# A change to a kernel

A Trainium2 kernel in raw Bass for eight cores. Each change is traced through the code before it is run; then its result is given, and at the end why.

## The inputs

From the reference program:

~~~python
kernel_name = 'mk_conv_seq_d1_conv_nchw256_8d740e'
_drawn_inputs = setup_inputs
def setup_inputs(seed: int = 0):
    np.random.seed(seed)
    _w = jnp.asarray
    def _rec_inputs():
        import jax
        import jax.numpy as jnp
        _gk = jax.random.key(seed)
        x = -0.0002091 + 1 * jax.random.normal(jax.random.fold_in(_gk, 1), (32, 256, 56, 56), jnp.float32)
        return x
    x = _rec_inputs()
    def _L0_conv_setup():
        import jax, jax.numpy as jnp
        import numpy as np
        B, C, H, W = (32, 256, 56, 56)
        WS = 7
        NH = 4
        DH = 64
        CMID = 256
        EPS = 1e-05
        def _depthwise(x, w):
            return jax.lax.conv_general_dilated(x, w, window_strides=(1, 1), padding='SAME', feature_group_count=x.shape[1], dimension_numbers=('NCHW', 'OIHW', 'NCHW'))
        key = jax.random.key(seed)
        ks = jax.random.split(key, 12)
        return {'x': jax.random.normal(ks[0], (B, C, H, W), jnp.float32), 'bn_gamma': jnp.ones((C,), jnp.float32), 'bn_beta': jnp.zeros((C,), jnp.float32), 'bn_mean': jnp.zeros((C,), jnp.float32), 'bn_var': jnp.ones((C,), jnp.float32), 'w_qk': jax.random.normal(ks[1], (2 * C, C), jnp.float32) * 0.05, 'w_v': jax.random.normal(ks[2], (CMID, C), jnp.float32) * 0.05, 'w_conv3': jax.random.normal(ks[3], (CMID, 1, 3, 3), jnp.float32) * 0.1, 'w_conv5': jax.random.normal(ks[4], (CMID, 1, 5, 5), jnp.float32) * 0.1, 'w_conv7': jax.random.normal(ks[5], (CMID, 1, 7, 7), jnp.float32) * 0.1, 'attn_w': jax.random.uniform(ks[6], (1, CMID, 1, 1), jnp.float32), 'c3_w': jax.random.uniform(ks[7], (1, CMID, 1, 1), jnp.float32), 'c5_w': jax.random.uniform(ks[8], (1, CMID, 1, 1), jnp.float32), 'c7_w': jax.random.uniform(ks[9], (1, CMID, 1, 1), jnp.float32), 'w_proj': jax.random.normal(ks[10], (C, CMID), jnp.float32) * 0.05}
    _L0_conv_all = _L0_conv_setup()
    _L0_conv_in = {k: v for k, v in _L0_conv_all.items() if k in ('bn_gamma', 'bn_beta', 'bn_mean', 'bn_var', 'w_qk', 'w_v', 'w_conv3', 'w_conv5', 'w_conv7', 'attn_w', 'c3_w', 'c5_w', 'c7_w', 'w_proj', )}
    del _L0_conv_all
    return {
        "x": x,
        "L0_conv_bn_gamma": _L0_conv_in["bn_gamma"],
        "L0_conv_bn_beta": _L0_conv_in["bn_beta"],
        "L0_conv_bn_mean": _L0_conv_in["bn_mean"],
        "L0_conv_bn_var": _L0_conv_in["bn_var"],
        "L0_conv_w_qk": _L0_conv_in["w_qk"],
        "L0_conv_w_v": _L0_conv_in["w_v"],
        "L0_conv_w_conv3": _L0_conv_in["w_conv3"],
        "L0_conv_w_conv5": _L0_conv_in["w_conv5"],
        "L0_conv_w_conv7": _L0_conv_in["w_conv7"],
        "L0_conv_attn_w": _L0_conv_in["attn_w"],
        "L0_conv_c3_w": _L0_conv_in["c3_w"],
        "L0_conv_c5_w": _L0_conv_in["c5_w"],
        "L0_conv_c7_w": _L0_conv_in["c7_w"],
        "L0_conv_w_proj": _L0_conv_in["w_proj"],
    }
def setup_inputs(seed=0):
    import zlib
    import numpy as np
    out = dict(_drawn_inputs(seed))
    spreads = {'L0_conv_bn_gamma': (1.0, 0.2),
     'L0_conv_bn_beta': (0.0, 0.1),
     'L0_conv_bn_mean': (0.0, 0.1),
     'L0_conv_bn_var': (1.0, 0.2)}
    factors = {}
    for name, (base, spread) in spreads.items():
        noise = np.random.default_rng([zlib.crc32(name.encode()), seed]).standard_normal(out[name].shape)
        drawn = base * np.exp(spread * noise) if base else spread * noise
        out[name] = jnp.asarray(drawn.astype(out[name].dtype))
    for name, factor in factors.items():
        out[name] = (out[name] * factor).astype(out[name].dtype)
    return out
~~~

## The kernel

This version passes the check below. Parts that the changes do not touch are left out, as marked.

~~~python
from contextlib import ExitStack
import concourse.bass as bass
from concourse import mybir
ALU = mybir.AluOpType
ACT = mybir.ActivationFunctionType
F32 = mybir.dt.float32
F16 = mybir.dt.float16
AX_X = mybir.AxisListType.X
NCORES = 8
P = 128
WS = 7
T = WS * WS
DH = 64
EPS = 1e-5
def window_attention_block(nc, x, w_qk_t, w_v_t, w_proj_t, bn, attn_w, conv7, conv5, conv3, conv_w, out):
    B, C, HW = x.shape
    H = W = 56
    N1, N2 = H // WS, W // WS
    KC = C // P
    ROW = N2 * T
    PAD = ROW + DH - T
    PAIRS = N2 // 2
    CP = P
    T2 = 2 * T
    BANK = 512
    WB = BANK // P
    NW = N1 * N2
    CB = BANK // NW
    CSTEPS = CP // (2 * CB)
    YW = 4
    SCALE = float(DH) ** -0.5
    G2 = 13
    UP = 64.0
# ... lines 34 to 39 stand in the diff
    with ctx:
        def sb(name, shape, dt=F32):
            return ctx.enter_context(nc.sbuf_tensor(name, shape, dt))
        def sem(name):
# ... lines 44 to 65 stand in the diff
        rs = sb("rs", [P, 2, N2])
        wqk = sb("wqk", [P, 2, KC, 2 * C], F16)
        wv = sb("wv", [P, 2, KC, 2, CP], F16)
        wp = sb("wp", [P, 2, 2, C], F16)
        ident = sb("ident", [P, P])
        zero = sb("zero", [P, 1])
        bnp = sb("bnp", [P, 4, KC])
        bna = sb("bna", [P, 5, KC])
        consts = sb("consts", [P, 2, KC])
# ... lines 75 to 84 stand in the diff
        weff_flat = xc_flat[0:T, NS:NS + NF].rearrange("p (u c) -> p u c", u=2)
        weff = xc_flat[0:T, NS:NS + NF].rearrange("p (u o e d) -> p u o e d", u=2, o=KC, e=2)
        stage, used = O[:].rearrange("p e r t -> p (e r t)"), [0]
# ... lines 88 to 90 left out
        NQ, NV = KC * 2 * C, KC * 2 * CP
        w_in = staged(NQ + NV + 2 * C)
# ... lines 93 to 101 left out
        pads_zero = sem("pads_zero")
# ... lines 103 to 112 left out
        taps_zero = sem("taps_cleared")
# ... lines 114 to 117 left out
        taps_hi = sem("taps_hi")
        taps_lo = sem("taps_lo")
# ... lines 120 to 125 left out
        x_loaded = sem("x_loaded")
        stored = sem("stored")
        xf_ready = sem("xf_ready")
        xn_hi = sem("xn_hi")
        xn_lo = sem("xn_lo")
# ... lines 131 to 137 stand in the diff
        s_done = sem("s_done")
        max_ready = sem("max_ready")
        s_read = sem("s_read")
        exp_ready = sem("exp_ready")
        sum_ready = sem("sum_ready")
        rec_ready = sem("rec_ready")
        p_ready = sem("p_ready")
# ... lines 145 to 151 stand in the diff
        conv_read = sem("conv_read")
        conv_read_b = sem("conv_second_read")
        ct_done = sem("ct_done")
# ... lines 155 to 159 left out
        res_done = sem("res_done")
        R1, R2, R4 = N1, 2 * N1, 4 * N1
# ... lines 162 to 170 left out
        PIECES = 8
        def piece(t, c):
            n = HW * KC // PIECES
            kc, at = divmod(c * n, HW)
            return t[:, kc, at:at + n]
        def pixels(t, r):
            v = t.rearrange("p (a i b j) -> p i j a b", a=WS, i=N1, b=WS, j=N2)
# ... lines 178 to 198 stand in the diff
            x0 = (r % N1 * N2 + b * WB) // YW
            return [(vq[:, u, x0 + x],
                     ps[:, VB + b, x * YW * CP:(x + 1) * YW * CP].rearrange("p (y c) -> p c y", y=YW))
                    for x in range(WB // YW)]
        def v_head(u, n, ob):
            x, y = window(n)
            return vq[:, u, x, ob * DH:(ob + 1) * DH, y]
        def pt_source(b):
# ... lines 207 to 223 stand in the diff
        def _(sp):
            def load(n, pieces):
                for c in pieces:
                    sp.dma_start(piece(xb[:, n % 2], c), piece(x_v[n], c)).then_inc(x_loaded, 16)
            def store(n, pieces):
                for c in pieces:
                    sp.dma_start(piece(out_v[n], c), piece(xb[:, n % 2], c)).then_inc(stored, 16)
            sp.dma_start(bnp[:], bn).then_inc(bn_loaded, 16)
            for kc in range(KC):
                sp.dma_start(rows_of(xb[:, 0, kc], 0, 1), rows_of(x_v[0][:, kc], 0, 1)).then_inc(x_first, 16)
            sp.dma_start(w_in[:, 0:NQ], w_qk_t).then_inc(wqk_loaded, 16)
            for dst, src in ((w7, conv7), (w5, conv5), (w3, conv3), (cw[:], conv_w), (aw[:], attn_w)):
                sp.dma_start(dst, src).then_inc(loads, 16)
            sp.dma_start(w_in[:, NQ:NQ + NV], w_v_t).then_inc(wv_loaded, 16)
# ... lines 238 to 272 stand in the diff
                    sp.wait_ge(res_done, B * R2 + 2 * (hi - 1) + kc + 1)
                    sp.dma_start(rows_of(out_v[last][:, kc], lo, hi),
                                 rows_of(xb[:, last % 2, kc], lo, hi)).then_inc(stored, 16)
            sp.wait_ge(stored, (last * PIECES + KC * (len(cuts) - 1)) * 16)
        @block.gpsimd
        def _(pool):
            nc.gpsimd.memset(zero[:], 0.0).then_inc(pads_zero, 1)
            nc.gpsimd.memset(ident[:], 0.0).then_inc(pool_chain, 1)
            nc.gpsimd.memset(ones[:], 1.0).then_inc(pool_chain, 1)
            nc.gpsimd.memset(shift_f32, 0.0).then_inc(pool_chain, 1)
            pool.wait_ge(pool_chain, 3)
            nc.gpsimd.affine_select(out=ident[:], in_=ident[:], compare_op=ALU.not_equal, fill=1.0, base=0,
# ... lines 285 to 291 stand in the diff
                lo, hi = max(0, b_out - R), min(WS, b_out + R + 1)
                mid = shift_f32[:, b_out, R:R + WS, lo:hi]
                m = nc.gpsimd.affine_select(out=mid, in_=mid, compare_op=ALU.not_equal, fill=1.0,
                                            base=-(lo - b_out + R), pattern=[[-WS, WS], [-1, hi - lo]],
# ... lines 296 to 307 stand in the diff
                pool.wait_ge(xn_hi, i * R1 + r)
                nc.gpsimd.tensor_tensor(low, whole, high, ALU.subtract).then_inc(xn_lo, 1)
            def normalise_p(i, r):
                for b in range(2):
                    pool.wait_ge(rec_ready, i * R2 + 2 * r + b + 1)
                    nc.gpsimd.tensor_tensor(Pw[:, b], Pw[:, b], rs[:, b].unsqueeze(2).broadcast_to([P, N2, T]),
                                            ALU.mult).then_inc(p_ready, 1)
            def xc_low(i, r):
                for b in range(2 if r < xc_pool(i) else 1):
                    t = slice(b * WB * T, (b + 1) * WB * T)
                    pool.wait_ge(xc_hi, i * R2 + 2 * r + b + 1)
# ... lines 319 to 325 stand in the diff
                ahead = i + 1 < B
                for r in range(1, N1):
                    normalise_p(i, r)
                    if ahead or r + 2 < N1:
# ... lines 330 to 336 left out
        def _(pe):
# ... lines 338 to 343 left out
            def build_taps(r, g):
                pe.wait_ge(shift_ready, 1)
                pe.wait_ge(weff_lo, 1)
# ... lines 347 to 354 stand in the diff
                        for e in range(2):
                            to = ps[DH * e:DH * e + T, OB + u, (k % WB) * P:(k % WB + 1) * P]
                            m = nc.tensor.matmul(to.rearrange("p (o d) -> p o d", d=DH),
                                                 shift[:, b, WS - 1 - a:2 * WS - 1 - a].rearrange("p a b -> p (a b)"),
                                                 weff[:, u, :, e], start=True, stop=True)
                m.then_inc(taps_done, 1)
            def project_qk(i, r, groups):
                pe.wait_ge(xn_lo, i * R1 + r + 1)
                for g in groups:
                    if r or g >= 2:
                        pe.wait_ge(qk_lo, i * R4 + 4 * r + g - 1)
                    h = QK_ORDER[g]
                    for n, (u, v) in enumerate(PASSES):
                        for kc in range(KC):
                            m = nc.tensor.matmul(tokens(ps[:, QKB + g % 2, 0:ROW]), wqk[:, u, kc, h * P:(h + 1) * P],
                                                 xn[:, v, r % 2, kc, :, 0:T], start=(n == 0 and kc == 0),
                                                 stop=(n == NP - 1 and kc == KC - 1))
                    m.then_inc(qk_done, 1)
            def project_v(i, r, b):
                if r == N1:
                    pe.wait_ge((conv_read, conv_read_b)[b], i * CSTEPS + LAST_V + 1)
                elif r:
                    pe.wait_ge(v_lo, i * R2 + 2 * (r - 1) + b + 1)
                    if r == 1:
                        pe.wait_ge(res_done, (i + 1) * R2)
                for j in range(b * WB, (b + 1) * WB):
                    for n, (u, v) in enumerate(PASSES):
                        for kc in range(KC):
                            for e in range(2):
                                m = nc.tensor.matmul(ps[DH * e:DH * (e + 1), VB + b, j % WB * CP:(j % WB + 1) * CP],
# ... lines 385 to 416 stand in the diff
                            m = nc.tensor.transpose(ps[:, OB + b, s:s + P],
# ... lines 418 to 433 stand in the diff
                if s == 0 and b == 0:
                    pe.wait_ge(v_lo, (i + 1) * R2)
                before = max((n for n in range(s) if CONVB[n] == first), default=None)
                if before is not None:
                    pe.wait_ge((conv_read, conv_read_b)[b], i * CSTEPS + before + 1)
                elif first == SB:
                    pe.wait_ge(s_read, (i + 1) * R2)
                elif first == QKB and i + 1 < B:
                    pe.wait_ge(qk_lo, (i + 1) * R4 + 4)
                elif first == OB:
                    pe.wait_ge(o_read, (i + 1) * R2)
                for n8 in range(CB):
# ... lines 446 to 454 stand in the diff
                    for b in range(2):
                        convolve_bank(i, s, b)
            def transpose_conv(i, r):
                if r == 0:
                    pe.wait_ge(conv_read, (i + 1) * CSTEPS)
                    pe.wait_ge(conv_read_b, (i + 1) * CSTEPS)
                for j in range(N2):
                    if r >= 2 and j % WB == 0:
# ... lines 463 to 469 stand in the diff
                by_vector = max(r + 1 - xc_pool(i), 0)
                pe.wait_ge(xc_lo, i * (R2 - XC_VECTOR) + 2 * (r + 1) - by_vector)
# ... lines 472 to 475 left out
                for ob in range(KC):
                    if r:
                        pe.wait_ge(res_done, (i + 1) * R2 + 2 * (r - 1) + ob + 1)
                    elif i + 1 < B:
                        pe.wait_ge(v_lo, (i + 1) * R2 + ob + 1)
                    for n, (u, v) in enumerate(PASSES):
                        for e in range(2):
                            m = nc.tensor.matmul(ps[:, VB + ob, 0:ROW], wp[:, u, e, ob * P:(ob + 1) * P],
                                                 xc[:, v, r % 2, e], start=(n == 0 and e == 0),
                                                 stop=(n == NP - 1 and e == 1))
                    m.then_inc(proj_done, 1)
            pe.wait_ge(ident_ready, 1)
# ... lines 488 to 494 stand in the diff
            pe.wait_ge(weights_lo, 1)
            for e in range(2):
                project_v(0, 0, e)
            transpose_weff()
            all_scores(0, 0)
            for g in TAPS_IN_ROW[0]:
                build_taps(0, g)
            for i in range(B):
# ... lines 503 to 547 stand in the diff
        def _(act):
            act.wait_ge(var_ready, 1)
            nc.scalar.activation(bna[:, 1], bna[:, 0], ACT.Sqrt).then_inc(root_ready, 1)
            act.wait_ge(pads_zero, 1)
            nc.scalar.copy(taps_f32[:, DVE_CLEARS:DVE_CLEARS + ACT_CLEARS],
                           zero[:].broadcast_to([P, ACT_CLEARS])).then_inc(taps_zero, 1)
            act.wait_ge(bn_ready, 1)
            def normalise(i, r, halves=range(KC)):
                image = i + r // N1
                if image == 0 and r == 0:
                    act.wait_ge(x_first, 16 * KC)
                elif image == 0 and r == 1:
                    act.wait_ge(x_second, 16 * KC)
                elif image == 0 and r == 4:
# ... lines 562 to 572 stand in the diff
                if r and 0 in groups:
                    act.wait_ge(s_done, i * R2 + 2 * r)
                for g in groups:
                    act.wait_ge(qk_done, i * R4 + 4 * r + g + 1)
                    nc.scalar.mul(*qk_parts(0, g), 1.0 / UP).then_inc(qk_hi, 1)
            def v_high(i, r, banks=range(2)):
                for b in banks:
                    if r == N1 and b == 0:
                        act.wait_ge(ct_done, i * R2 + 2)
                    act.wait_ge(v_done, i * R2 + 2 * r + b + 1)
                    for dst, src in v_parts(0, r, b):
                        m = nc.scalar.mul(dst, src, 1.0 / UP)
                    m.then_inc(v_hi, 1)
            def exponentials(i, r, halves=range(2)):
                for b in halves:
                    act.wait_ge(s_read, i * R2 + 2 * r + b + 1)
                    nc.scalar.activation(Pw[:, b], Pw[:, b], ACT.Exp, scale=SCALE).then_inc(exp_ready, 1)
            def pt_high(i, r, banks):
                for b in banks:
                    act.wait_ge(pt_done, i * R2 + 2 * r + b + 1)
                    nc.scalar.copy(tokens(pt[:, 0, b]), pt_source(b)).then_inc(pt_hi, 1)
            def read_o(i, r):
                act.wait_ge(pv_done, i * R1 + r + 1)
# ... lines 596 to 604 stand in the diff
                act.wait_ge(conv_done, i * C2 + 2 * s + 1)
                nc.scalar.mul(*conv_part(s, 0), 1.0 / (UP * UP_OUT)).then_inc(conv_read, 1)
            def xc_high(i, r):
                if r >= 2:
                    act.wait_ge(proj_done, i * R2 + 2 * (r - 1))
                for b in range(2):
                    act.wait_ge(xcs_ready, i * R2 + 2 * r + b + 1)
                    t = slice(b * WB * T, (b + 1) * WB * T)
                    nc.scalar.copy(xc[:, 0, r % 2, :, t], O[:, :, r, t]).then_inc(xc_hi, 1)
            def read_taps(g):
                act.wait_ge(taps_done, g + 1)
                for u in range(2 - g % 2):
                    for e in range(2):
                        m = nc.scalar.copy(*tap_part(g, u, e))
                    m.then_inc((taps_hi, taps_lo)[u], 1)
            normalise(0, 0)
            act.wait_ge(wqk_loaded, 16)
            for half in range(2):
# ... lines 623 to 629 stand in the diff
            act.wait_ge(loads, 16 * 5)
            nc.scalar.mul(aw[:], aw[:], 1.0 / UP_OUT).then_inc(aw_ready, 1)
            act.wait_ge(wp_loaded, 16)
            nc.scalar.mul(wp[:, 0].rearrange("p e n -> p (e n)"), w_in[:, NQ + NV:], UP_OUT).then_inc(weights_hi, 1)
            for e in range(2):
                v_high(0, 0, (e,))
# ... lines 636 to 642 stand in the diff
            for i in range(B):
# ... lines 644 to 677 stand in the diff
                xc_high(i, 0)
                if ahead:
                    v_high(i, N1, (1,))
# ... lines 681 to 687 left out
        def _(dve):
# ... lines 689 to 712 left out
            def weights_low(n):
                w, cols, up = ((wv, slice(NQ, NQ + NV), UP), (wp, slice(NQ + NV, NQ + NV + 2 * C), UP_OUT))[n]
                dve.wait_ge(weights_hi, n + 1)
# ... lines 716 to 722 stand in the diff
                then(nc.vector.tensor_copy(high0[:, kc], whole[:, kc]))
                m = nc.vector.tensor_tensor(low0[:, kc], whole[:, kc], high0[:, kc], ALU.subtract)
            m.then_inc(xn_lo, 1)
            for half in range(2):
                dve.wait_ge(wqk_hi, half + 1)
                high, w = wqk_half(half, 0)
                low(wqk_half(half, 1)[0], w, UP, high).then_inc(wqk_lo, 1)
            nc.vector.memset(sm[:], 0.0).then_inc(res_done, R2)
            def qk_low(i, r, groups):
                for g in groups:
                    dve.wait_ge(qk_hi, i * R4 + 4 * r + g + 1)
                    low(*qk_parts(1, g), 1.0 / UP, qk_parts(0, g)[0]).then_inc(qk_lo, 1)
            def v_low(i, r, banks=range(2)):
                for b in banks:
                    dve.wait_ge(v_hi, i * R2 + 2 * r + b + 1)
                    for (dst, src), (high, _) in zip(v_parts(1, r, b), v_parts(0, r, b)):
                        m = low(dst, src, 1.0 / UP, high)
                    m.then_inc(v_lo, 1)
# ... lines 741 to 748 left out
            def softmax_sum(i, r, halves=range(2)):
                for b in halves:
                    n = i * R2 + 2 * r + b + 1
                    dve.wait_ge(exp_ready, n)
                    nc.vector.tensor_reduce(sm[:, b], Pw[:, b], AX_X, ALU.add).then_inc(sum_ready, 1)
                    dve.wait_ge(sum_ready, n)
                    nc.vector.reciprocal(rs[:, b], sm[:, b]).then_inc(rec_ready, 1)
# ... lines 756 to 760 left out
            def read_conv(i, s):
                if s == 0:
                    dve.wait_ge(pv_done, (i + 1) * R1)
                dve.wait_ge(conv_done, i * C2 + 2 * s + 2)
                dst, src = conv_part(s, 1)
                nc.vector.tensor_scalar(dst, src, 1.0 / (UP * UP_OUT), None, ALU.mult).then_inc(conv_read_b, 1)
# ... lines 767 to 787 left out
            def read_taps(g):
                if g % 2 == 0:
                    return
                dve.wait_ge(taps_done, g + 1)
                for e in range(2):
                    m = nc.vector.tensor_copy(*tap_part(g, 1, e))
                m.then_inc(taps_lo, 1)
# ... lines 795 to 811 left out
            nc.vector.tensor_copy(shift, shift_f32).then_inc(shift_ready, 1)
            v_low(0, 0)
# ... lines 814 to 820 stand in the diff
                read_taps(g)
            for i in range(B):
# ... lines 823 to 848 stand in the diff
                if ahead:
                    v_low(i, N1, (0,))
# ... lines 851 to 865 left out
def kernel(x, L0_conv_bn_gamma, L0_conv_bn_beta, L0_conv_bn_mean, L0_conv_bn_var, L0_conv_w_qk, L0_conv_w_v,
# ... lines 867 to 872 left out
    B, C, H, W = x.shape
    KC = C // P
# ... lines 875 to 903 left out
~~~

## The check

Each version is built for the chip and then run in the instruction-level simulator with its race detector on. The run must end, and the outputs must be finite and agree with the reference within bounds. A version can fail by a data race, a semaphore race, a deadlock, NaN or inf, wrong values, a read of memory that it has not written, or a refusal by the build. The simulator fills memory that was never written with NaN and refuses most reads of bytes that still belong to an earlier tile.

## Change 1, to the kernel above

~~~diff
--- before.py
+++ after.py
@@ -34,6 +34,8 @@
     UP_OUT = 8.0
     PASSES = ((0, 0), (0, 1), (1, 0))
     NP = len(PASSES)
+    QUARTERS = ((0, 0), (1, 1), (0, 1), (1, 0))
+    UNITS = KC * PAIRS
     TAP_GROUPS = -(-T // WB)
     WARM_UP = 15
     ctx = ExitStack()
@@ -44,22 +46,20 @@
             return ctx.enter_context(nc.semaphore(name))
         ps = ctx.enter_context(nc.psum_tensor("ps", [P, 8, BANK], F32))
         QKB, VB, SB, OB = 0, 2, 4, 6
-        QK_ORDER = (2, 3, 0, 1)
-        CONVB = (SB, VB, QKB, SB, VB, OB, SB, QKB)
+        QK_ORDER = (0, KC, 1, KC + 1)
+        CONVB = (VB, SB, QKB, VB, SB, OB, SB, QKB)
         CTB = (OB, QKB)
         LAST_V = max(n for n, bank in enumerate(CONVB) if bank == VB)
         xb = sb("xb", [P, 2, KC, HW])
-        xf = sb("xf", [P, KC, ROW])
+        xf = sb("xf", [P, 2, KC, ROW])
         xn = sb("xn", [P, 2, 2, KC, N2, DH], F16)
         q = sb("q", [P, 2, KC, PAD], F16)
         k = sb("k", [P, 2, KC, ROW], F16)
-        kd_flat = sb("kd", [P, 2 * KC * 2 * ROW], F16)
         vc = sb("vc", [P, NW * CP])
         O = sb("O", [P, 2, N1, ROW])
         taps = sb("taps", [P, 2 * CP * T2 + P - T2], F16)
         Pn = sb("Pn", [P, PAIRS, KC, 2, DH])
         pt = sb("pt", [P, 2, 2, ROW], F16)
-        PT_flat = sb("PT", [P, 2 * 2 * 2 * ROW], F16)
         xc_flat = sb("xc", [P, 2 * 2 * 2 * ROW], F16)
         mx = sb("mx", [P, 2, N2])
         sm = sb("sm", [P, 2, N2])
@@ -75,10 +75,6 @@
         aw = sb("aw", [P, 2])
         ones = sb("ones", [P, 1])
         cw = sb("cw", [P, 3, KC])
-        kd = kd_flat[:].rearrange("p (u o e w t) -> p u o e w t", u=2, o=KC, e=2, t=T)
-        kd_rows = kd_flat[:].rearrange("p (u o e t) -> p u o e t", u=2, o=KC, e=2)
-        PT = PT_flat[:].rearrange("p (u e r o w q) -> p u e r o w q", u=2, e=2, r=PAIRS, o=KC, w=2)
-        PT_rows = PT_flat[:].rearrange("p (u e b q) -> p u e b q", u=2, e=2, b=2)
         xc = xc_flat[:].rearrange("p (u r e t) -> p u r e t", u=2, r=2, e=2)
         NS, NF = WS * G2 * WS, 2 * C
         shift = xc_flat[0:T, 0:NS].rearrange("p (c a b) -> p c a b", a=G2, b=WS)
@@ -131,7 +127,6 @@
         qk_done = sem("qk_done")
         qk_hi = sem("qk_hi")
         qk_lo = sem("qk_lo")
-        k_spread = sem("k_spread")
         v_done = sem("v_done")
         v_hi = sem("v_hi")
         v_lo = sem("v_lo")
@@ -145,7 +140,6 @@
         pt_done = sem("pt_done")
         pt_hi = sem("pt_hi")
         pt_lo = sem("pt_lo")
-        p_spread = sem("p_spread")
         pv_done = sem("pv_done")
         o_read = sem("o_read")
         conv_done = sem("conv_done")
@@ -178,21 +172,23 @@
             return v[:, r]
         def tokens(t):
             return t.rearrange("p (j t) -> p j t", t=T)
-        Pw = Pn[:, :, :, :, 0:T].rearrange("p (b r) o e k -> p b (r o e) k", b=2)
+        Pw = Pn[:, :, :, :, 0:T].rearrange("p r o e k -> p e (r o) k")
         S = ps[:, SB:SB + 2, 0:ROW].rearrange("p b (g k) -> p b g k", k=T)
-        vq = vc[:].bitcast(F16).rearrange("p (x c u y) -> p u x c y", x=NW // YW, u=2, y=YW)
-        conv = vc[0:T2].rearrange("p (x c y) -> p x c y", x=NW // YW, y=YW)
+        vq = vc[:].bitcast(F16).rearrange("p (u x c y) -> p u x c y", u=2, x=NW // YW, y=YW)
+        conv = vc[0:T2].rearrange("p (h x c y) -> p h x c y", h=2, x=NW // YW, y=YW // 2)
         tap_cols = taps[:, 0:2 * CP * T2].rearrange("p (u c k) -> p u c k", u=2, c=CP)
         taps_f32 = taps[:].bitcast(F32)
         TAP_WORDS = (2 * CP * T2 + P - T2) // 2
         DVE_CLEARS, ACT_CLEARS = TAP_WORDS // 8, TAP_WORDS // 8
+        CLEAR = TAP_WORDS // 16
         def qk_parts(u, g):
             src = ps[:, QKB + g % 2, 0:ROW]
             h = QK_ORDER[g]
             return (q[:, u, h, 0:ROW] if h < KC else k[:, u, h - KC]), src
         def wqk_half(half, u):
-            n = slice((1 - half) * C, (2 - half) * C)
-            return wqk[:, u, :, n], w_in[:, 0:NQ].rearrange("p (k n) -> p k n", k=KC)[:, :, n]
+            def cols(t):
+                return t.rearrange("p (g o c) -> p g o c", o=KC, c=P)[:, :, half]
+            return cols(wqk[:, u].rearrange("p k n -> p (k n)")), cols(w_in[:, 0:NQ])
         def window(n):
             return divmod(n, YW)
         def v_parts(u, r, b):
@@ -207,17 +203,17 @@
             return ps[:, OB + b].rearrange("p (g q) -> p g q", q=DH)[:, :, 0:T]
         def conv_part(s, b):
             cps = slice((2 * s + b) * CB, (2 * s + b + 1) * CB)
-            return conv[:, :, cps], ps[0:T2, CONVB[s] + b].rearrange("p (n x y) -> p x n y", n=CB, y=YW)
+            return conv[:, :, :, cps], ps[0:T2, CONVB[s] + b].rearrange("p (n h x y) -> p h x n y", n=CB, h=2, y=YW // 2)
         def tap_part(g, u, e):
             n = min(WB, T - g * WB)
             return (tap_cols[DH * e:DH * e + T, u, :, T * e + g * WB:T * e + g * WB + n],
                     ps[DH * e:DH * e + T, OB + u, 0:n * P].rearrange("p (k c) -> p c k", k=n))
         TAPS_BY_ROW = (0, 0, 1, 3, 5, 7, 9, 11, TAP_GROUPS)
-        def v_early(i, r):
-            return (range(2) if r == 1 else range(1)) if i == 0 and r < N1 else ()
-        SCORES_BY_ROW = (0, 8, 12)
+        def v_leads(i, r):
+            return i == 0 or r != 1
+        SCORES_BY_ROW = (0, 4, 6)
         SHIFT_ROWS, SUM_ROWS = (2, 3), (5, 6)
-        CONV_BEFORE = 2
+        CONV_BEFORE = 3
         TAPS_IN_ROW = [range(*TAPS_BY_ROW[r:r + 2]) for r in range(N1)]
         block = ctx.enter_context(nc.Block())
         @block.sync
@@ -238,35 +234,16 @@
             for kc in range(KC):
                 sp.dma_start(rows_of(xb[:, 0, kc], 1, 4), rows_of(x_v[0][:, kc], 1, 4)).then_inc(x_second, 16)
             sp.dma_start(w_in[:, NQ + NV:], w_proj_t).then_inc(wp_loaded, 16)
-            def spread_k(i, r):
-                sp.wait_ge(qk_lo, i * R4 + 4 * r + KC)
-                for e in range(2):
-                    p = slice(DH * e, DH * (e + 1))
-                    sp.dma_start(kd_rows[p, :, :, e], k[p]).then_inc(k_spread, 16)
-            def spread_p(i, r):
-                if i == 0 and r == 0:
-                    sp.wait_ge(pads_zero, 6)
-                sp.wait_ge(pt_lo, i * R2 + 2 * (r + 1))
-                for e in range(2):
-                    p = slice(DH * e, DH * (e + 1))
-                    sp.dma_start(PT_rows[p, :, e], pt[p]).then_inc(p_spread, 16)
-            spread_k(0, 0)
             for kc in range(KC):
                 sp.dma_start(rows_of(xb[:, 0, kc], 4, N1), rows_of(x_v[0][:, kc], 4, N1)).then_inc(x_loaded, 16)
-            half = PIECES // 2
             for i in range(B):
-                for r in range(1, N1 + 1):
-                    if r < N1 or i + 1 < B:
-                        spread_k(i, r)
-                    spread_p(i, r - 1)
-                    if i and r <= 2:
-                        if r == 1:
-                            sp.wait_ge(res_done, (i + 1) * R2)
-                        store(i - 1, range((r - 1) * half, r * half))
-                    if i + 1 < B and r in (3, 4):
-                        if r == 3:
-                            sp.wait_ge(stored, i * PIECES * 16)
-                        load(i + 1, range((r - 3) * half, (r - 2) * half))
+                if i:
+                    sp.wait_ge(res_done, (i + 1) * R2)
+                    store(i - 1, range(PIECES))
+                if i + 1 < B:
+                    if i:
+                        sp.wait_ge(stored, i * PIECES * 16)
+                    load(i + 1, range(PIECES))
             last, cuts = B - 1, (0, 5, N1)
             for lo, hi in zip(cuts, cuts[1:]):
                 for kc in range(KC):
@@ -285,7 +262,6 @@
                                     pattern=[[-1, P]], channel_multiplier=1).then_inc(ident_ready, 1)
             nc.gpsimd.memset(xn[:].rearrange("p u b k j t -> p (u b k j) t")[:, :, T:], 0.0).then_inc(pads_zero, 1)
             nc.gpsimd.memset(q[:].rearrange("p u o t -> p (u o) t")[:, :, ROW:], 0.0).then_inc(pads_zero, 1)
-            nc.gpsimd.memset(kd_flat[:].bitcast(F32), 0.0).then_inc(pads_zero, 1)
             nc.gpsimd.memset(Pn[:].rearrange("p r o e k -> p (r o e) k")[:, :, T:], 0.0).then_inc(pads_zero, 1)
             R = WS // 2
             for b_out in range(WS):
@@ -296,12 +272,15 @@
                                             channel_multiplier=1)
             m.then_inc(shift_drawn, 1)
             pool.wait_ge(bn_ready, 1)
-            nc.gpsimd.memset(taps_f32[:, DVE_CLEARS + ACT_CLEARS:], 0.0).then_inc(taps_zero, 1)
+            for lo in range(DVE_CLEARS + ACT_CLEARS, TAP_WORDS, CLEAR):
+                m = nc.gpsimd.memset(taps_f32[:, lo:min(lo + CLEAR, TAP_WORDS)], 0.0)
+            m.then_inc(taps_zero, 1)
             def split_xn(i, r):
                 if r >= 2:
                     pool.wait_ge(v_done, i * R2 + 2 * (r - 1))
+                    pool.wait_ge(qk_done, i * R4 + 4 * (r - 1))
                 pool.wait_ge(xf_ready, KC * (i * R1 + r + 1))
-                whole = xf[:].rearrange("p k (j t) -> p k j t", t=T)
+                whole = xf[:, r % 2].rearrange("p k (j t) -> p k j t", t=T)
                 high, low = (xn[:, u, r % 2, :, :, 0:T] for u in range(2))
                 nc.gpsimd.tensor_tensor(high, whole, ones[:].unsqueeze(2).unsqueeze(3).broadcast_to([P, KC, N2, T]),
                                         ALU.mult).then_inc(xn_hi, 1)
@@ -319,7 +298,6 @@
                     nc.gpsimd.tensor_tensor(xc[:, 1, r % 2, :, t], O[:, :, r, t], xc[:, 0, r % 2, :, t],
                                             ALU.subtract).then_inc(xc_lo, 1)
             split_xn(0, 1)
-            nc.gpsimd.memset(PT_flat[:].bitcast(F32), 0.0).then_inc(pads_zero, 1)
             split_xn(0, 2)
             normalise_p(0, 0)
             for i in range(B):
@@ -347,8 +325,8 @@
                 if g:
                     pe.wait_ge(taps_hi, g)
                     pe.wait_ge(taps_lo, g)
-                if r:
-                    pe.wait_ge(pt_lo, 2 * r)
+                if r >= 2:
+                    pe.wait_ge(o_read, 2 * (r - 1))
                 for k in range(g * WB, min(g * WB + WB, T)):
                     a, b = k // WS, k % WS
                     for u in range(2):
@@ -385,32 +363,32 @@
                                                      xn[:, u, r % 2, kc, j], wv[:, v, kc, e],
                                                      start=(n == 0 and kc == 0), stop=(n == NP - 1 and kc == KC - 1))
                 m.then_inc(v_done, 1)
-            def scores_start(i, r):
-                pe.wait_ge(qk_lo, i * R4 + 4 * (r + 1))
-                pe.wait_ge(k_spread, (i * R1 + r + 1) * 2 * 16)
             def scores(i, r, g):
-                p, ob, w = g // 4, g // 2 % 2, g % 2
-                t = (2 * p + w) * T
-                b, s = p // 2, (p % 2 * KC + ob) * T2
-                if r and g % N2 == 0:
-                    pe.wait_ge(s_read, i * R2 + 2 * (r - 1) + b + 1)
+                ob, p = divmod(g, PAIRS)
+                pe.wait_ge(qk_lo, i * R4 + 4 * r + 2 * (ob + 1))
+                if r and g == 0:
+                    pe.wait_ge(s_read, i * R2 + 2 * r)
+                s = (p * KC + ob) * T
                 for n, (u, v) in enumerate(PASSES):
-                    m = nc.tensor.matmul(tokens(ps[DH * w:DH * (w + 1), SB + b, s:s + T2]), q[:, u, ob, t:t + DH],
-                                         kd[:, v, ob, :, 2 * p + w], start=(n == 0), stop=(n == NP - 1))
-                if g % N2 == N2 - 1:
-                    m.then_inc(s_done, 1)
+                    for e, w in QUARTERS:
+                        t = (2 * p + w) * T
+                        m = nc.tensor.matmul(ps[DH * w:DH * (w + 1), SB + e, s:s + T],
+                                             q[DH * e:DH * (e + 1), u, ob, t:t + DH],
+                                             k[DH * e:DH * (e + 1), v, ob, t:t + T],
+                                             start=(n == 0), stop=(n == NP - 1))
+                        if g == UNITS - 1 and n == NP - 1 and (e, w) in QUARTERS[2:]:
+                            m.then_inc(s_done, 1)
             def all_scores(i, r):
-                scores_start(i, r)
-                for g in range(2 * N2):
+                for g in range(UNITS):
                     scores(i, r, g)
             def transpose_p(i, r):
                 if r:
                     pe.wait_ge(o_read, i * R2 + 2 * r)
                 if i == 0:
-                    pe.wait_ge(taps_hi, TAPS_BY_ROW[min(r + 1, N1)])
-                    pe.wait_ge(taps_lo, TAPS_BY_ROW[min(r + 1, N1)])
+                    pe.wait_ge(taps_hi, TAPS_BY_ROW[min(r + 2, N1)])
+                    pe.wait_ge(taps_lo, TAPS_BY_ROW[min(r + 2, N1)])
+                pe.wait_ge(p_ready, i * R2 + 2 * (r + 1))
                 for b in range(2):
-                    pe.wait_ge(p_ready, i * R2 + 2 * r + b + 1)
                     for p in range(2 * b, 2 * b + 2):
                         for ob in range(KC):
                             s = ((p % 2) * KC + ob) * P
@@ -418,16 +396,17 @@
                                                     Pn[:, p, ob].rearrange("p e k -> p (e k)"), ident[:])
                     m.then_inc(pt_done, 1)
             def attend(i, r):
-                pe.wait_ge(p_spread, (i * R1 + r + 1) * 2 * 16)
-                if i == 0:
-                    pe.wait_ge(taps_hi, TAPS_BY_ROW[min(r + 2, N1)])
-                    pe.wait_ge(taps_lo, TAPS_BY_ROW[min(r + 2, N1)])
+                pe.wait_ge(pt_lo, i * R2 + 2 * (r + 1))
+                pe.wait_ge(v_lo, i * R2 + 2 * (r + 1))
                 for j in range(N2):
                     for n, (u, v) in enumerate(PASSES):
-                        for ob in range(KC):
-                            to = ps[DH * ob:DH * (ob + 1), OB + j // WB, j % WB * T2:(j % WB + 1) * T2]
-                            m = nc.tensor.matmul(tokens(to), v_head(u, r * N2 + j, ob),
-                                                 PT[:, v, :, j // 2, ob, j % 2], start=(n == 0), stop=(n == NP - 1))
+                        for e, ob in QUARTERS:
+                            rows = slice(DH * e, DH * (e + 1))
+                            at = (j // 2 % 2 * KC + ob) * T2 + j % 2 * T
+                            m = nc.tensor.matmul(ps[DH * ob:DH * (ob + 1), OB + e, j * T:(j + 1) * T],
+                                                 v_head(u, r * N2 + j, ob)[rows],
+                                                 pt[rows, v, j // WB, at:at + T],
+                                                 start=(n == 0), stop=(n == NP - 1))
                 m.then_inc(pv_done, 1)
             def convolve_bank(i, s, b):
                 first = CONVB[s]
@@ -446,9 +425,9 @@
                     cp = (2 * s + b) * CB + n8
                     for n, (u, v) in enumerate(PASSES):
                         at = (u * CP + cp) * T2
-                        to = ps[:, first + b, n8 * NW:(n8 + 1) * NW].rearrange("p (x y) -> p x y", y=YW)
+                        to = ps[:, first + b, n8 * NW:(n8 + 1) * NW].rearrange("p (h x y) -> p x h y", h=2, y=YW // 2)
                         m = nc.tensor.matmul(to, taps[:, at:at + P],
-                                             vq[:, v, :, cp], start=(n == 0), stop=(n == NP - 1))
+                                             vq[:, v, :, cp].rearrange("p x (h y) -> p x h y", h=2), start=(n == 0), stop=(n == NP - 1))
                 m.then_inc(conv_done, 1)
             def convolve(i, steps):
                 for s in steps:
@@ -463,7 +442,7 @@
                         pe.wait_ge(xcs_ready, i * R2 + 2 * (r - 2) + j // WB + 1)
                     x, y = window(r * N2 + j)
                     m = nc.tensor.transpose(ps[:, CTB[r % 2] + j // WB, j % WB * T2:(j % WB + 1) * T2],
-                                            conv[:, x, :, y], ident[0:T2, 0:T2])
+                                            conv[:, y // 2, x, :, y % 2], ident[0:T2, 0:T2])
                     if j % WB == WB - 1:
                         m.then_inc(ct_done, 1)
             def project_out(i, r):
@@ -488,7 +467,7 @@
             pe.wait_ge(bn_ready, 1)
             for _ in range(WARM_UP):
                 nc.tensor.transpose(ps[:, OB, 0:P], ident[:], ident[:])
-            pe.wait_ge(pads_zero, 5)
+            pe.wait_ge(pads_zero, 4)
             for half in range(2):
                 pe.wait_ge(wqk_lo, half + 1)
                 project_qk(0, 0, (2 * half, 2 * half + 1))
@@ -503,45 +482,38 @@
                 ahead = i + 1 < B
                 for r in range(1, N1 + 1):
                     taps_here = TAPS_IN_ROW[r] if i == 0 and r < N1 else ()
-                    early = v_early(i, r)
-                    if r >= 2 and not early:
-                        attend(i, r - 2)
+                    if r < N1 and v_leads(i, r):
+                        project_v(i, r, 0)
+                        for g in taps_here[0:1]:
+                            build_taps(r, g)
+                        project_v(i, r, 1)
+                        for g in taps_here[1:]:
+                            build_taps(r, g)
                     if r < N1 or ahead:
                         project_qk(i, r, (0, 1))
-                    if r >= 2 and early:
-                        attend(i, r - 2)
-                    for e in early:
-                        project_v(i, r, e)
+                    else:
+                        convolve(i, range(CONV_BEFORE))
                     transpose_p(i, r - 1)
-                    if r < N1 and not early:
-                        project_v(i, r, 0)
                     if r < N1 or ahead:
                         project_qk(i, r, (2, 3))
-                    for g in taps_here[0:1]:
-                        build_taps(r, g)
+                    if r < N1 and not v_leads(i, r):
+                        for b in range(2):
+                            project_v(i, r, b)
+                    attend(i, r - 1)
                     if r < N1:
-                        if 1 not in early:
-                            project_v(i, r, 1)
-                        for g in taps_here[1:]:
-                            build_taps(r, g)
                         all_scores(i, r)
-                before = CONV_BEFORE if ahead else CONV_BEFORE + 1
-                convolve(i, range(before))
-                attend(i, N1 - 1)
-                convolve(i, range(before, CSTEPS))
+                convolve(i, range(0 if ahead else CONV_BEFORE, CSTEPS))
                 if ahead:
                     project_v(i, N1, 0)
                 transpose_conv(i, 0)
                 if ahead:
                     project_v(i, N1, 1)
                 transpose_conv(i, 1)
-                if ahead:
-                    scores_start(i, N1)
                 for r in range(N1):
                     if r + 2 < N1:
                         transpose_conv(i, r + 2)
                     if ahead:
-                        for g in range(*(SCORES_BY_ROW + (2 * N2,) * N1)[r:r + 2]):
+                        for g in range(*(SCORES_BY_ROW + (UNITS,) * N1)[r:r + 2]):
                             scores(i, N1, g)
                     project_out(i, r)
         @block.scalar
@@ -562,11 +534,11 @@
                     act.wait_ge(x_loaded, 16 * KC)
                 elif r == N1:
                     act.wait_ge(x_loaded, (KC + image * PIECES) * 16)
-                if r:
-                    act.wait_ge(xn_lo, i * R1 + r)
+                if r >= 2:
+                    act.wait_ge(xn_lo, i * R1 + r - 1)
                 for kc in halves:
                     nc.scalar.activation(
-                        xf[:, kc].rearrange("p (j a b) -> p j a b", a=WS, b=WS),
+                        xf[:, r % 2, kc].rearrange("p (j a b) -> p j a b", a=WS, b=WS),
                         pixels(xb[:, image % 2, kc], r % N1), ACT.Identity,
                         bias=bna[:, 3, kc:kc + 1], scale=bna[:, 2, kc:kc + 1]).then_inc(xf_ready, 1)
             def qk_high(i, r, groups):
@@ -596,9 +568,7 @@
                 if i == 0 and r == 0:
                     act.wait_ge(aw_ready, 1)
                 for e in range(2):
-                    nc.scalar.mul(O[:, e, r].rearrange("p (b j q) -> p b j q", b=2, j=WB),
-                                  ps[:, OB:OB + 2, 0:WB * T2].rearrange("p b (j e q) -> p e b j q", e=2, q=T)[:, e],
-                                  aw[:, e:e + 1]).then_inc(o_read, 1)
+                    nc.scalar.mul(O[:, e, r], ps[:, OB + e, 0:ROW], aw[:, e:e + 1]).then_inc(o_read, 1)
             def read_conv(i, s):
                 if s == 0:
                     act.wait_ge(pv_done, (i + 1) * R1)
@@ -623,7 +593,7 @@
                 nc.scalar.mul(*wqk_half(half, 0), UP).then_inc(wqk_hi, 1)
             act.wait_ge(wv_loaded, 16)
             nc.scalar.mul(wv[:, 0].rearrange("p k e n -> p (k e n)"), w_in[:, NQ:NQ + NV], UP).then_inc(weights_hi, 1)
-            act.wait_ge(pads_zero, 5)
+            act.wait_ge(pads_zero, 4)
             qk_high(0, 0, (0, 1))
             normalise(0, 1)
             qk_high(0, 0, (2, 3))
@@ -636,7 +606,6 @@
             act.wait_ge(weff_t_done, 1)
             nc.scalar.mul(weff_flat[:, 0], ps[0:T, OB, 0:C], UP).then_inc(weff_hi, 1)
             normalise(0, 2)
-            exponentials(0, 0)
             act.wait_ge(taps_zero, 3)
             for g in TAPS_IN_ROW[0]:
                 read_taps(g)
@@ -644,34 +613,29 @@
                 ahead = i + 1 < B
                 for r in range(1, N1 + 1):
                     taps_here = TAPS_IN_ROW[r] if i == 0 and r < N1 else ()
-                    early = v_early(i, r)
-                    if r >= 2 and not early:
-                        read_o(i, r - 2)
+                    if i == 0 or r > 1:
+                        exponentials(i, r - 1, (0,))
+                    if r < N1 and v_leads(i, r):
+                        v_high(i, r, (0,))
+                    if i == 0 or r > 1:
+                        exponentials(i, r - 1, (1,))
+                    if r < N1 and v_leads(i, r):
+                        v_high(i, r, (1,))
+                    for g in taps_here:
+                        read_taps(g)
+                    if r < N1 and (ahead or r + 2 < N1):
+                        normalise(i, r + 2, (0,))
                     if r < N1 or ahead:
                         qk_high(i, r, (0, 1))
-                    if r >= 2 and early:
-                        read_o(i, r - 2)
-                    v_high(i, r, early)
                     pt_high(i, r - 1, (0, 1))
-                    if r < N1 and not early:
-                        v_high(i, r, (0,))
                     if r < N1 or ahead:
                         qk_high(i, r, (2, 3))
-                    for g in taps_here[0:1]:
-                        read_taps(g)
-                    if r < N1:
-                        if 1 not in early:
-                            v_high(i, r, (1,))
-                        for g in taps_here[1:]:
-                            read_taps(g)
-                        for b in range(2):
-                            if ahead or r + 2 < N1:
-                                normalise(i, r + 2, (b,))
-                            exponentials(i, r, (b,))
-                for s in (0, 1):
-                    read_conv(i, s)
-                read_o(i, N1 - 1)
-                for s in range(2, CSTEPS):
+                    if r < N1 and not v_leads(i, r):
+                        v_high(i, r, (0, 1))
+                    read_o(i, r - 1)
+                    if r < N1 and (ahead or r + 2 < N1):
+                        normalise(i, r + 2, (1,))
+                for s in range(CSTEPS):
                     read_conv(i, s)
                 if ahead:
                     v_high(i, N1, (0,))
@@ -716,7 +680,7 @@
                 names = "abc"[:len(w.shape) - 2]
                 flat = f"p {' '.join(names)} -> p ({' '.join(names)})"
                 low(w[:, 1].rearrange(flat), w_in[:, cols], up, w[:, 0].rearrange(flat)).then_inc(weights_lo, 1)
-            whole = xf[:].rearrange("p k (j t) -> p k j t", t=T)
+            whole = xf[:, 0].rearrange("p k (j t) -> p k j t", t=T)
             high0, low0 = (xn[:, u, 0, :, :, 0:T] for u in range(2))
             for kc in range(KC):
                 dve.wait_ge(xf_ready, kc + 1)
@@ -814,7 +778,6 @@
             dve.wait_ge(weff_hi, 1)
             low(weff_flat[:, 1], ps[0:T, OB, 0:C], UP, weff_flat[:, 0]).then_inc(weff_lo, 1)
             softmax_shift(0, 0)
-            softmax_sum(0, 0)
             weights_low(1)
             dve.wait_ge(taps_zero, 3)
             for g in TAPS_IN_ROW[0]:
@@ -823,26 +786,21 @@
                 ahead = i + 1 < B
                 for r in range(1, N1 + 1):
                     taps_here = TAPS_IN_ROW[r] if i == 0 and r < N1 else ()
+                    if i == 0 or r > 1:
+                        softmax_sum(i, r - 1)
+                    if r < N1 and v_leads(i, r):
+                        v_low(i, r)
+                    for g in taps_here:
+                        read_taps(g)
                     if r < N1 or ahead:
                         qk_low(i, r, (0, 1))
-                    early = v_early(i, r)
                     pt_low(i, r - 1, (0, 1))
-                    if r < N1 and not early:
-                        v_low(i, r, (0,))
                     if r < N1 or ahead:
-                        qk_low(i, r, (2,))
-                    for g in taps_here[0:1]:
-                        read_taps(g)
-                    if r < N1 or ahead:
-                        qk_low(i, r, (3,))
-                    if early:
-                        v_low(i, r, (0,))
+                        qk_low(i, r, (2, 3))
+                    if r < N1 and not v_leads(i, r):
+                        v_low(i, r)
                     if r < N1:
-                        for g in taps_here[1:]:
-                            read_taps(g)
                         softmax_shift(i, r)
-                        softmax_sum(i, r)
-                        v_low(i, r, (1,))
                 for s in range(CSTEPS):
                     read_conv(i, s)
                 combine(i, 0)
~~~

### Trace

1. The diff in order.
- Constants: `QUARTERS` and `UNITS = 8` are added; `QK_ORDER` becomes (0,2,1,3); `CONVB` is permuted.
- Buffers: `xf` gets two slots; `kd`, `PT`, `k_spread` and `p_spread` go.
- Views: `Pw` is grouped by e; `vq` is (u x c y); `conv` is (h x c y). `wqk_half`, `conv_part`, `v_leads`, `SCORES_BY_ROW` and `CONV_BEFORE` change.
- SP: the spreads go; stores and loads are whole images.
- Pool: the kd and PT memsets go; the taps clear is split; `split_xn` gains a `qk_done` wait and reads `xf[:, r % 2]`.
- PE: `build_taps`, `scores`, `transpose_p`, `attend` and `convolve_bank` change. The row loop puts `project_v(i, r, 0)` before `project_qk(i, r, (0, 1))`.
- ACT: the `normalise` wait becomes `r >= 2`; `read_o` is simpler; the order is changed.
- DVE: the order is changed.

2. Scores, as numbers. N1 = N2 = 8, T = 49, ROW = 392. Unit g gives ob = g//4, p = g%4, s = (2p+ob)*49; the largest is 343, ending at 392, inside one 512-word bank. Do two row tiles share a bank? Row tile e reads `q[DH * e:...]` and writes `SB + e`, so each bank has one row tile. `Pw` as `p e (r o) k` has the same group index 2p+ob. `s_done` rises on the last (0,1) and (1,0) quarters. Those finish banks SB and SB+1 in that order, and the Trainium skill (TensorE) says MATMULs complete in program order. Closed.

3. q and k. Half 0 of `wqk_half` takes column blocks o=0 of q and k, h = 0 and 2, which are groups 0 and 1 of `QK_ORDER`. `scores` for ob=0 waits for `qk_lo` +2 and for ob=1 for +4. WAR is held by `act.wait_ge(s_done, i * R2 + 2 * r)`. Closed.

4. Attend. `transpose_p` puts (e,k) on partitions and (w,query) on columns; `pt` column ((p%2)*2+ob)*98 + w*49. For j=5: p=2, w=1, b=1, and `at` = (0+ob)*98+49. They match. Row tile e writes `OB + e`, again one row tile per bank. Rows 49..63 of each half are in the contraction: `pt` there comes from the zeroed tail of `Pn`, and v there comes from the zeroed tail of `xn`. `pt_lo` and `v_lo` waits are present. `read_o` takes `OB + e` into `O[:, e, r]`, whose partitions are 64*ob+d. Closed.

5. The vc overlay. `vq(u,x,c)` is 4 fp16 = 8 bytes; `conv(h,x,c)` is 2 fp32 = 8 bytes at the same place with h=u. Channel c's results land only on channel c's v. The first read of conv banks waits `pv_done` (i+1)*8. In the matmul, PSUM column h*32+x*2+y is matched by `conv_part` and by `conv[:, y // 2, x, :, y % 2]`. For the next image, row 0 uses x=0,1, freed by `ct_done` i*16+2. `conv_part` now has four free dims, but h and x merge on both sides (4096 = 16*256, 32 = 16*2). Whether the builder needs that merge is not settled here.

6. Conv banks. Last image: steps 0,1,2 use VB, SB, QKB, each first use. VB is covered by the `v_lo` wait, SB by the `s_read` wait, and QKB by the `qk_lo` wait of the last `scores`. `attend(i, 7)` follows without needing `conv_read`. LAST_V = 3. No cycle appears.

7. xf slots and `xn_lo` counts. `normalise(0, 1)` no longer waits for `xn_lo` 1. Can Pool's row 1 increment come before DVE's row 0 one? ACT reaches `normalise(0, 1)` after `qk_high(0, 0, (0, 1))`, which waits for `qk_done`, which follows PE's `xn_lo` >= 1. So row 0's increment is first. For r=2, `xn_lo` >= 1 means slot 0 was split. Closed.

8. The moved `project_v`. It reads `xn[:, u, r % 2, kc, j]`. Who orders that after the split of row r? Its printed waits are: `conv_read` when r == N1; otherwise `v_lo` i*16+2(r-1)+b+1; and `res_done` when r == 1. None is on `xn_lo`. The only printed wait of that kind is in `project_qk`: `pe.wait_ge(xn_lo, i * R1 + r + 1)`. In the old row loop, `project_qk(i, r, (0, 1))` came before every `project_v(i, r, ...)`. In the new one `v_leads(0, 1)` is true and `project_v(0, 1, 0)` is first.

9. First trip, i=0, r=1. PE has passed `xn_lo` >= 1, `pads_zero` 4, the weight waits and `qk_lo` 4. `TAPS_IN_ROW[0]` is range(0,0), so no tap wait is met there. Then `project_v(0, 1, 0)` waits for `v_lo` >= 1 and `res_done` >= 16, the latter supplied by DVE's `memset(sm[:])`. It reads slot 1 of `xn`, written by Pool's `split_xn(0, 1)`, which raises `xn_lo` to 2.

10. Is there an indirect order? Pool's only increments after that split are `xn_hi`, `xn_lo`, `p_ready` and `xc_lo`; `pads_zero`, `shift_drawn` and `taps_zero` are all issued before it, and the PT memset after it is removed. PE first waits `p_ready` in `transpose_p(0, 0)`, after `project_v`. ACT's `normalise(0, 2)` waits only `xn_lo` >= 1, which is row 0. `v_lo` 1 comes from row 0's v. So nothing printed orders the write of slot 1 with PE's read.

11. Later trips. At r=2 PE has passed `p_ready` 2, from `normalise_p(0, 0)`, issued after `split_xn(0, 2)`. At r=3 PE has `p_ready` 4, from `normalise_p(0, 1)`, which comes in Pool's loop before the left-out body that prepares row 3. ACT's `normalise(i, r+1)`, met at r-1, waits `xn_lo` >= i*8+r, one short of the i*8+r+1 that row r needs. The gap recurs.

12. Other places. `build_taps` waits `o_read` 2(r-1), which frees OB after attend r-2; `transpose_p(r-1)` waits for the taps of row r. `split_xn` waits both `v_done` and `qk_done` for row r-2. SP stores image i-1 after `res_done` (i+1)*16 and loads after `stored`. These hold.

13. Ranking. The missing `xn_lo` wait is present on every schedule, from the first image's row 1. If PE is early, it also reads slot 1 of `xn` before Pool has written it. The four-dim `conv_part` operand is a lesser risk of a build refusal. The forecast is a data race on `xn`, between `split_xn(0, 1)` and `project_v(0, 1, 0)`.

Verdict before the run: it fails with a data race (chance of passing: 6 in 100).

### Result

The version failed with a data race.

~~~text
RaceCondition: Single-core race (core 0)
READ(xn) without proper synchronization with prior op WRITE(xn) which is Pool instruction #34, but this READ is only synchronized with Pool instructions through #20.
Prior Instruction I-178 :  PL TensorTensor wait:S[xf_ready]>=4 out=[dt.float16@xn_set+1024:[[4096, 128], [64, 16], [1, 49]]] in=[dt.float32@xf_set+784:[[1568, 128], [1, 784]], dt.float32@ones_set:[[1, 128], [0, 2], [0, 8], [0, 49]]] op=AluOpType.mult  update:S[xn_hi]++1
Current Instruction I-839 :  PE Matmult wait:S[res_done]>=16 out=[dt.float32@ps_set+1024:[[4096, 64], [1, 128]]] in=[dt.float16@wv_set:[[1024, 128], [1, 128]], dt.float16@xn_set+1024:[[4096, 128], [1, 64]]] start_tensor_calc=True stop_tensor_calc=False tile_size=(128, 64) tile_position=(0, 0) 
~~~

## Trying a fix

Steps 8 to 10 found this fault. Pool #34 is `split_xn(0, 1)` writing the high half at `xn_set+1024`, slot 1; the PE read carries `S[res_done]>=16` and knows Pool only through #20. `project_v` itself needs the row's `xn_lo` wait, because its place before `project_qk` is intended.

~~~diff
--- before.py
+++ after.py
@@ -350,4 +350,5 @@
                     m.then_inc(qk_done, 1)
             def project_v(i, r, b):
+                pe.wait_ge(xn_lo, i * R1 + r + 1)
                 if r == N1:
                     pe.wait_ge((conv_read, conv_read_b)[b], i * CSTEPS + LAST_V + 1)
~~~

In `split_xn` the row's `xn_lo` increment follows the low half's subtraction, which itself waits for `xn_hi`, so both halves are ordered before the matmul. Row r's split needs only rows r-2 of `v_done`, `qk_done` and the softmax, so no cycle appears; at r == N1 the count is already passed. The run reached the detector, which eases the four-dim `conv_part` worry, but a later race or a wrong value hidden behind this early stop remains possible. Chance of passing: 83 in 100.

The patched version failed with a semaphore race.

~~~text
SemaphoreRace: Activation (I-14352) waits for semaphore $129 x_loaded >= 32, which can be met by SP (I-65) (incremented it to 16), SP (I-66) (incremented it to 32) and also by SP (I-73) (incremented it to 144), SP (I-74) (incremented it to 160): on hardware the wait may pass after either.
~~~

### A second try, on top of the first

The first cause was right and its race on `xn` is gone; a second fault it hid now shows. For image 0, row 4, `normalise` waits `x_loaded` >= 16 * KC = 32, meant for the two row 4 to N1 DMAs, SP I-65 and I-66. The new SP loop reaches `load(1, range(PIECES))` at i = 0 with no wait, and its eight increments carry the count from 32 to 160, I-73 and I-74 being the last two. DMAs in flight together finish in no fixed order, so pieces of image 1 can supply the 32. The old loop put the loads behind the spreads' waits. SP has to wait for the first two DMAs before that load. Later loads already follow `res_done`, which comes after the preceding image wait.

~~~diff
--- before.py
+++ after.py
@@ -237,4 +237,5 @@
             for kc in range(KC):
                 sp.dma_start(rows_of(xb[:, 0, kc], 4, N1), rows_of(x_v[0][:, kc], 4, N1)).then_inc(x_loaded, 16)
+            sp.wait_ge(x_loaded, 16 * KC)
             for i in range(B):
                 if i:
~~~

After the wait every increment of image 1 is ordered behind the two that the count of 32 means, which is sufficient even if ACT waits later. Those DMAs have no waits between them and SP, so no cycle arises. The `stored` counts keep their order: each batch is waited for before the next, except the last two, which the final total covers. Another race or wrong values hidden by this stop are the remaining risk. Chance of passing: 85 in 100.

The patched version passed the check.

The pass confirms that both races are gone. The patch cures both faults, though it was not run on a chip. It gives up the overlap of image 1's load with the two `x_loaded` DMAs of image 0. The first forecast's "needs only" is false: `split_xn` also waits for `xf_ready`. Its softmax link, and the order of `res_done` in the second cause, rest partly on left-out lines.

## Why change 1 failed

The deciding rule for `xn` is from the Trainium skill (the big picture): engines run in parallel and only a semaphore orders them. Before the change, `project_qk(i, r, (0, 1))` ran ahead of every `project_v` of its row, so its `xn_lo` wait covered the v matmuls too.

The second fault has its own rule. For a wait for at least a count, an increment that it did not count is safe when it is ordered after the wait or after the increments that the wait counted. The load of image 1 was ordered after neither. Before the change the `spread_k` and `spread_p` waits of the first rows stood in front of it.

A chip could be harmed too: PE could read slot 1 of `xn` before Pool has written it, and ACT could read rows of image 0 that have not landed (neither was run).

The trace in hindsight. Steps 8 to 10 decided it. Step 12 is false in "loads after `stored`" and "These hold": at i=0 neither `if i:` body runs, so `load(1, ...)` follows the two first-image loads with no wait, which is the semaphore race that the first try's run reported and the trace missed. Step 11's row 3 rested on Pool's left-out loop body. The pass of the patched version shows that the four-dim `conv_part` operand builds; it does not show whether the builder needs the merge of step 5.

To carry over. When calls on one engine are reordered, list the waits that the formerly first call performed for the later ones, and check that each moved read still has its own. When interleaved waits are deleted from a DMA queue, check every trip, the first included, for increments that may now meet an earlier wait.
